# A change to a kernel

A Trainium2 kernel in Tile for eight cores. Each change is traced through the code before it is run; then its result is given, and at the end why.

## The inputs

From the reference program:

~~~python
kernel_name = 'mk_prb_d1_jaxref_r8_c1e1c4'
~~~

The reference program's inputs, by name, type and shape, before any split over the cores:

~~~text
L0_attn_x: bfloat16 [4, 512, 128]
L0_attn_Wq: bfloat16 [128, 128]
L0_attn_Wk: bfloat16 [128, 128]
L0_attn_Wv: bfloat16 [128, 128]
L0_attn_Wo: bfloat16 [128, 128]
L0_attn_W_down_kv: bfloat16 [128, 32]
L0_attn_W_up_k: bfloat16 [32, 128]
L0_attn_W_up_v: bfloat16 [32, 128]
L0_ffn_Wr: bfloat16 [8, 128]
L0_ffn_br: bfloat16 [8]
L0_ffn_W1: bfloat16 [8, 512, 128]
L0_ffn_b1: bfloat16 [8, 512]
L0_ffn_W2: bfloat16 [8, 128, 512]
L0_ffn_b2: bfloat16 [8, 128]
L0_ffn_ln_w: bfloat16 [128]
L0_ffn_ln_b: bfloat16 [128]
~~~

## The kernel

This version passes the check below.

~~~python
import numpy as np
import ml_dtypes
import concourse.bass as bass
import concourse.tile as tile
from concourse import mybir
from concourse.libnrt import PhysicalAddress
from concourse.replica_groups import get_dma_mask_from_physical
from concourse.libnrt import logical_to_physical_core_id
F32 = mybir.dt.float32
BF16 = mybir.dt.bfloat16
ALU = mybir.AluOpType
ACTF = mybir.ActivationFunctionType
C_DECAY = 0.01 * 0.01
NH = 16
E = 8
def input_shard_spec():
    return {"L0_attn_x": (("core_a", "core_b"), None, None)}
def _tables():
    u = np.arange(256)
    c = C_DECAY
    pos = np.exp(c * u)
    neg = np.exp(-c * u)
    rows = np.concatenate([pos, neg])[None, :].astype(np.float32)
    scale = 1.0 / (np.sqrt(np.float32(128.0)) + 1e-8)
    p = np.arange(128)
    cst = np.zeros((128, 260), np.float32)
    for t in (0, 1):
        v = 128 * t + p
        f = pos if t == 0 else neg
        d = np.exp(-c * np.abs(v[:, None] - v[None, :]))
        cst[:, 128 * t:128 * t + 128] = d / (f[v][:, None] * f[v][None, :])
    for q in range(128):
        cst[q, 256 + (q % 32) // 8] = scale
    return rows, cst
def kernel(tc, ins, outs):
    nc = tc.nc
    out = outs[0]
    rows_np, cst_np = _tables()
    rows_d = nc.inline_tensor(rows_np)
    cst_d = nc.inline_tensor(cst_np)
    id_d = nc.inline_tensor(np.eye(128).astype(ml_dtypes.bfloat16))
    ET = mybir.EngineType
    with (
        tc.sbuf_pool(name="c", bufs=1) as cp,
        tc.sbuf_pool(name="w", bufs=2) as wp,
        tc.psum_pool(name="big", bufs=3) as pbig,
        tc.psum_pool(name="sm", bufs=2) as psm,
        tc.manual_schedule(engines={ET.PE, ET.DVE, ET.Activation, ET.Pool, ET.SP}),
    ):
        def S(shape, dt, name):
            return cp.tile(shape, dt, name=name)
        def PF(name):
            return psm.tile([128, 512], F32, name=name, tag="sm")
        def PB(name):
            return psm.tile([128, 512], BF16, name=name, tag="sm")
        V, A, G, T, Y = nc.vector, nc.scalar, nc.gpsimd, nc.tensor, nc.sync
        x_bf = S([128, 4, 128], BF16, "x_bf")
        dec = S([128, 512], F32, "dec")
        ident = S([128, 128], BF16, "ident")
        cst = S([128, 260], F32, "cst")
        diag = cst[:, 0:256]
        mask4 = cst[:, 256:260]
        wr = S([8, 128], BF16, "wr")
        W1T = [S([128, 1, 2048], BF16, "W1Ta"), S([128, 1, 2048], BF16, "W1Tb")]
        W2T = [S([128, 4, 512], BF16, "W2Ta"), S([128, 4, 512], BF16, "W2Tb")]
        b1 = S([128, 128], BF16, "b1")
        wqkv = S([128, 4, 128], BF16, "wqkv")
        wd = S([128, 32], BF16, "wd")
        wu = S([32, 256], BF16, "wu")
        br = S([128, 8], BF16, "br")
        lnw = S([128, 128], BF16, "lnw")
        lnb = S([128, 128], BF16, "lnb")
        b2 = S([128, 128], BF16, "b2")
        zb = S([128, 512], BF16, "zb")
        ones = S([128, 128], BF16, "ones")
        mhalf = S([128, 4], F32, "mhalf")
        eps = S([128, 1], F32, "eps")
        junk = S([128, 1], F32, "junk")
        vA = S([128, 4, NH, 9], BF16, "vA")
        gat = [S([128, 8, 128], BF16, "gat0"), S([128, 8, 128], BF16, "gat1")]
        w1v = ins["L0_ffn_W1"].rearrange("e f h -> (e f) h")
        w2v = ins["L0_ffn_W2"].rearrange("e h f -> (e h) f")
        def row(nm, n):
            return ins[nm].rearrange("(o e) -> o e", o=1).to_broadcast([128, n])
        V.memset(eps[:], 1e-5)
        V.memset(zb[:], 0.0)
        V.memset(b2[:], 0.0)
        Y.dma_start(out=x_bf[:], in_=ins["L0_attn_x"][0].rearrange("(a p) d -> p a d", p=128))
        Y.dma_start(out=W1T[0][:], in_=w1v[0:2048, :], transpose=True)
        A.dma_start(out=ident[:], in_=id_d[:, :])
        A.activation(junk[:], eps[:], ACTF.Sqrt)
        b1v = ins["L0_ffn_b1"].rearrange("e (c f) -> (e c) f", f=128)
        for g in range(2, 4):
            A.dma_start(out=b1[32 * g:32 * g + 32, :], in_=b1v)
        A.dma_start(out=wqkv[:, 1, :], in_=ins["L0_attn_Wk"][:, :])
        A.dma_start(out=wqkv[:, 2, :], in_=ins["L0_attn_Wv"][:, :])
        for g in range(2):
            G.dma_start(out=b1[32 * g:32 * g + 32, :], in_=b1v)
        G.dma_start(out=wr[:], in_=ins["L0_ffn_Wr"][:, :])
        G.dma_start(out=wd[:], in_=ins["L0_attn_W_down_kv"][:, :])
        G.dma_start(out=wu[:, 0:128], in_=ins["L0_attn_W_up_k"][:, :])
        G.dma_start(out=wu[:, 128:256], in_=ins["L0_attn_W_up_v"][:, :])
        G.memset(ones[:], 1.0)
        G.memset(mhalf[:], -0.5)
        G.dma_start(out=br[:], in_=row("L0_ffn_br", 8))
        G.dma_start(out=cst[:], in_=cst_d[:, :])
        G.memset(vA[:], 1.0)
        hv = V.snap(V.partition_id() % 2)
        Y.dma_start(out=dec[:], in_=rows_d[0:1, :].to_broadcast([128, 512]))
        Y.dma_start(out=W1T[1][:], in_=w1v[2048:4096, :], transpose=True)
        Y.dma_start(out=W2T[0][:], in_=w2v[0:512, :], transpose=True)
        Y.dma_start(out=W2T[1][:], in_=w2v[512:1024, :], transpose=True)
        def own(hr, t):
            return x_bf[:, bass.ds(hr * 2 + t, 1), :]
        def oth(hr, t):
            return x_bf[:, bass.ds((1 - hr) * 2 + t, 1), :]
        wps = pbig.tile([128, 1024], F32, name="wps", tag="big")
        for i in range(9):
            T.matmul(wps[:, 0:512], zb[:, 0:128], zb[:], start=True, stop=True)
        ht = T.snap(T.partition_id() % 2)
        st = S([128, 4, 6], F32, "st")
        mv = S([128, 4, 2], F32, "mv")
        ve = S([128, 4], F32, "ve")
        rstd = S([128, 4], F32, "rstd")
        xn = S([128, 4, 128], BF16, "xn")
        xnT = S([128, 512], BF16, "xnT")
        for t in range(2):
            V.bn_stats(st[:, t:t + 1, :], own(hv, t))
        for t in range(2):
            V.bn_aggr(mv[:, t, :], st[:, t, :])
        A.activation(ve[:, 0:2], mv[:, 0:2, 1], ACTF.Sqrt, bias=eps[:])
        A.dma_start(out=wqkv[:, 0, :], in_=ins["L0_attn_Wq"][:, :])
        V.reciprocal(rstd[:, 0:2], ve[:, 0:2])
        for t in range(2):
            V.tensor_scalar(xn[:, t:t + 1, :], own(hv, t), mv[:, t, 0:1], rstd[:, t:t + 1], ALU.subtract, ALU.mult)
        gT = S([128, E, 4, 256], BF16, "gT")
        hps = {}
        def up_tile(e):
            hps[e] = pbig.tile([128, 4, 256], F32, name="hp", tag="big")
        def up_bias(e, first):
            for k in range(2):
                for m in range(2):
                    g = 32 * (2 * k + m)
                    r = g + (e + k) * 4 + 2 * m
                    st_ = first or k == 1
                    T.matmul(hps[e + k][:, 2 * m:2 * m + 2, :], b1[g:g + 32, :], ident[g:g + 32, r:r + 2].unsqueeze(2).to_broadcast([32, 2, 256]), start=st_, stop=not st_)
        def up_mm(e, first):
            for c in range(4):
                f0 = (e % 4) * 512 + c * 128
                T.matmul(hps[e][:, c, :], W1T[e // 4][:, 0, f0:f0 + 128], xnT[:, 0:256], start=(first and c % 2 == 0), stop=(not first and c % 2 == 1))
        def gelu(e):
            A.activation(gT[:, e, :, :], hps[e][:], ACTF.Gelu)
        psn = PB("ps_n")
        for t in range(2):
            T.transpose(psn[:, t * 128:(t + 1) * 128], xn[:, t, :], ident[:])
        V.tensor_copy(xnT[:, 0:256], psn[:, 0:256])
        up_tile(0)
        up_tile(1)
        up_bias(0, True)
        up_mm(0, False)
        up_mm(1, False)
        gelu(0)
        gelu(1)
        for t in range(2):
            V.bn_stats(st[:, 2 + t:3 + t, :], oth(hv, t))
        for t in range(2):
            V.bn_aggr(mv[:, 2 + t, :], st[:, 2 + t, :])
        V.tensor_scalar_add(ve[:, 2:4], mv[:, 2:4, 1], 1e-5)
        G.tensor_tensor(rstd[:, 2:4], ve[:, 2:4], mhalf[:, 0:2], ALU.pow)
        G.dma_start(out=b2[0:8, :], in_=ins["L0_ffn_b2"][:, :])
        G.dma_start(out=lnb[:], in_=row("L0_ffn_ln_b", 128))
        G.dma_start(out=lnw[:], in_=row("L0_ffn_ln_w", 128))
        G.dma_start(out=wqkv[:, 3, :], in_=ins["L0_attn_Wo"][:, :])
        hg = G.snap(G.partition_id() % 2)
        wrT = S([128, 8], BF16, "wrT")
        xT = S([128, 256], BF16, "xT")
        psx = PB("ps_x")
        T.transpose(psx[:, 256:264], wr[:], ident[0:8, 0:8])
        for t in range(2):
            T.transpose(psx[:, t * 128:(t + 1) * 128], own(ht, t), ident[:])
        sT = S([128, 128], BF16, "sT")
        aT = S([32, 128], BF16, "aT")
        mkv = S([128, 256], BF16, "mkv")
        pss = PF("ps_s")
        T.matmul(pss[:, 0:128], wqkv[:, 1, :], ident[:], start=True, stop=False)
        T.matmul(pss[:, 0:128], wqkv[:, 2, :], ident[:], start=False, stop=True)
        V.tensor_copy(wrT[:], psx[:, 256:264])
        V.tensor_copy(xT[:], psx[:, 0:256])
        V.tensor_copy(sT[:], pss[:, 0:128])
        up_tile(2)
        up_mm(2, True)
        for t in range(2):
            V.tensor_scalar(xn[:, 2 + t:3 + t, :], oth(hv, t), mv[:, 2 + t, 0:1], rstd[:, 2 + t:3 + t], ALU.subtract, ALU.mult)
        Sm = S([128, 8], F32, "Sm")
        lg = S([128, 2, 8], F32, "lg")
        lt = S([128, 2, 8], F32, "lt")
        mx = S([128, 2, 8], F32, "mx")
        dd = S([128, 2], F32, "dd")
        th = S([128, 2], F32, "th")
        w2 = S([128, 2], F32, "w2")
        cw = S([128, 8, 2], F32, "cw")
        up_tile(3)
        up_bias(2, False)
        psa = PF("ps_a")
        T.matmul(psa[0:32, 0:128], wd[:], sT[:], start=True, stop=True)
        V.tensor_copy(aT[:], psa[0:32, 0:128])
        rps = PF("rps")
        T.matmul(rps[:, 0:8], ones[:], wrT[:], start=True, stop=True)
        for a in range(2):
            T.matmul(rps[:, 8 + a * 8:16 + a * 8], xT[:, a * 128:(a + 1) * 128], wrT[:], start=True, stop=True)
        V.tensor_copy(Sm[:], rps[:, 0:8])
        for a in range(2):
            V.scalar_tensor_tensor(lt[:, a, :], Sm[:], mv[:, a, 0:1], rps[:, 8 + a * 8:16 + a * 8], ALU.mult, ALU.subtract, reverse1=True)
        for a in range(2):
            V.scalar_tensor_tensor(lg[:, a, :], lt[:, a, :], rstd[:, a:a + 1], br[:], ALU.mult, ALU.add)
        gelu(2)
        up_mm(3, False)
        gelu(3)
        pst = PB("ps_t")
        for t in range(2):
            T.transpose(pst[:, t * 128:(t + 1) * 128], xn[:, 2 + t, :], ident[:])
        V.tensor_copy(xnT[:, 256:512], pst[:, 0:256])
        psm_ = PF("ps_m")
        T.matmul(psm_[:, 0:256], aT[:], wu[:], start=True, stop=True)
        V.tensor_copy(mkv[:], psm_[:, 0:256])
        up_tile(4)
        up_mm(4, True)
        for a in range(2):
            V.max(mx[:, a, :], lg[:, a, :])
        V.tensor_sub(dd[:], mx[:, :, 0], mx[:, :, 1])
        qsb = S([128, 2, 256], BF16, "qsb")
        qm = S([128, 2, 4, 256], BF16, "qm")
        qps = PF("qps")
        T.matmul(qps[:, 0:256], wqkv[:, 0, :], xnT[:, 0:256], start=True, stop=True)
        kT = S([128, 512], BF16, "kT")
        kps = PF("kps")
        T.matmul(kps[:], mkv[:, 0:128], xnT[:], start=True, stop=True)
        dself = dec[:].rearrange("p (b u) -> p b u", b=4)[:, 0::3, :]
        V.tensor_tensor(qsb[:, 0, :].rearrange("p (b u) -> p b u", b=2), qps[:, 0:256].rearrange("p (b u) -> p b u", b=2), dself, ALU.mult)
        V.tensor_tensor(qsb[:, 1, :], qps[:, 0:256], dec[:, bass.ds(hv * 256, 256)], ALU.mult)
        V.tensor_tensor(kT[:, 0:256].rearrange("p (b u) -> p b u", b=2), kps[:, 0:256].rearrange("p (b u) -> p b u", b=2), dself, ALU.mult)
        V.scalar_tensor_tensor(kT[:, 256:512], kps[:, 256:512], float(np.exp(-C_DECAY * 256.0)), dec[:, bass.ds((1 - hv) * 256, 256)], ALU.mult, ALU.mult)
        up_tile(5)
        up_bias(4, False)
        gelu(4)
        up_mm(5, False)
        gelu(5)
        up_tile(6)
        up_mm(6, True)
        for j in range(4):
            V.tensor_scalar(qm[:, :, j, :], qsb[:], mask4[:, j:j + 1], None, ALU.mult)
        vps = PF("vps")
        for t in range(4):
            T.matmul(vps[:, t * 128:(t + 1) * 128], xnT[:, t * 128:(t + 1) * 128], mkv[:, 128:256], start=True, stop=True)
        up_tile(7)
        up_bias(6, False)
        gelu(6)
        up_mm(7, False)
        A.activation(th[:], dd[:], ACTF.Tanh, scale=0.5)
        gelu(7)
        V.tensor_copy(vA[:, :, :, 0:8], vps[:].rearrange("p (t h d) -> p t h d", t=4, h=NH))
        V.tensor_scalar(w2[:], th[:], -0.5, 0.5, ALU.mult, ALU.add)
        for a in range(2):
            V.tensor_scalar(lt[:, a, :], lg[:, a, :], mx[:, a, 1:2], w2[:, a:a + 1], ALU.is_ge, ALU.mult)
            V.tensor_scalar(cw[:, :, a], lg[:, a, :], mx[:, a, 0:1], th[:, a:a + 1], ALU.is_ge, ALU.mult)
        V.tensor_add(cw[:], cw[:], lt[:].rearrange("p a e -> p e a"))
        acc = S([128, 2, 128], F32, "acc")
        xnf = S([128, 2, 128], F32, "xnf")
        xlb = S([128, 2, 128], F32, "xlb")
        for a in range(2):
            G.tensor_scalar(xnf[:, a:a + 1, :], own(hg, a), mv[:, a, 0:1], rstd[:, a:a + 1], ALU.subtract, ALU.mult)
        for a in range(2):
            G.tensor_tensor(xlb[:, a:a + 1, :], own(hg, a), lnb[:].unsqueeze(1), ALU.add)
        for a in range(2):
            G.memset(gat[a][:], 0.0)
        base = S([128, 2, 128], F32, "base")
        fin = [S([128, 128], BF16, "fin0"), S([128, 128], BF16, "fin1")]
        oT = S([128, 2, 128], BF16, "oT")
        yps, tmps = {}, {}
        def moe_down(e):
            if e % 2 == 0:
                yps[e // 2] = psm.tile([128, 4, 128], F32, name="yp", tag="sm")
            yp = yps[e // 2]
            for a in range(2):
                T.matmul(yp[:, (e % 2) * 2 + a, :], ident[:, e:e + 1].to_broadcast([128, 128]), b2[:], start=True, stop=False)
                for c in range(4):
                    T.matmul(yp[:, (e % 2) * 2 + a, :], gT[:, e, c, a * 128:(a + 1) * 128], W2T[e // 4][:, c, (e % 4) * 128:(e % 4 + 1) * 128], start=False, stop=(c == 3))
        def moe_add(k, first=False):
            tmp = wp.tile([128, 4, 128], F32, name="tmp", tag="tmp")
            V.tensor_tensor(tmp[:], yps[k][:], cw[:, 2 * k:2 * k + 2, :].rearrange("p e a -> p (e a)").unsqueeze(2).to_broadcast([128, 4, 128]), ALU.mult)
            for q in range(2):
                G.tensor_tensor(acc[:], xnf[:] if first and q == 0 else acc[:], tmp[:, 2 * q:2 * q + 2, :], ALU.add)
        st2 = S([128, 2, 6], F32, "st2")
        mv2 = S([128, 2, 2], F32, "mv2")
        ve2 = S([128, 2], F32, "ve2")
        rs2 = S([128, 2], F32, "rs2")
        def moe_stats():
            for a in range(2):
                V.bn_stats(st2[:, a, :], acc[:, a, :])
            for a in range(2):
                V.bn_aggr(mv2[:, a, :], st2[:, a, :])
            V.tensor_scalar_add(ve2[:], mv2[:, :, 1], 1e-12)
            G.tensor_tensor(rs2[:], ve2[:], mhalf[:, 0:2], ALU.pow)
        def moe_base():
            V.scalar_tensor_tensor(base[:, 0, :], acc[:, 0, :], mv2[:, 0, 0:1], lnw[:], ALU.subtract, ALU.mult)
            V.scalar_tensor_tensor(base[:, 0, :], base[:, 0, :], rs2[:, 0:1], xlb[:, 0, :], ALU.mult, ALU.add)
            G.tensor_scalar(base[:, 1, :], acc[:, 1, :], mv2[:, 1, 0:1], rs2[:, 1:2], ALU.subtract, ALU.mult)
            G.tensor_tensor(base[:, 1, :], base[:, 1, :], lnw[:], ALU.mult)
            G.tensor_tensor(base[:, 1, :], base[:, 1, :], xlb[:, 1, :], ALU.add)
        tiles = []
        for a in range(2):
            n = [(a, 2, 0), (a, 2, 1), (a, 3, 0), (a, 3, 1), (a, 1 - a, 0), (a, 1 - a, 1)]
            d = [(a, a, 0), (a, a, 1)]
            tiles += [n[0], n[1], n[2], n[3], d[0], n[4], d[1], n[5]]
        NT = len(tiles)
        sps, exs, ops = {}, {}, {}
        def scores(i):
            a, kt, gp = tiles[i]
            var = 1 if kt >= 2 else 0
            sp = pbig.tile([128, 2, 4, 128], F32, name="sp", tag="big")
            sps[i] = sp
            for gg in range(2):
                g = gp * 2 + gg
                T.matmul(sp[:, gg, :, :], kT[32 * g:32 * g + 32, kt * 128:(kt + 1) * 128], qm[32 * g:32 * g + 32, var, :, a * 128:(a + 1) * 128], start=True, stop=True)
            if kt == a:
                V.tensor_tensor(sp[:].rearrange("p g j u -> p (g j) u"), sp[:].rearrange("p g j u -> p (g j) u"), diag[:, a * 128:(a + 1) * 128].unsqueeze(1).to_broadcast([128, 8, 128]), ALU.mult)
        def expo(i):
            ex = wp.tile([128, 8, 128], BF16, name="ex", tag="ex", bufs=4)
            exs[i] = ex
            A.activation(ex[:], sps[i][:].rearrange("p g j u -> p (g j) u"), ACTF.Exp)
        def av(i):
            a, kt, gp = tiles[i]
            if i % 8 == 0:
                ops[a] = PF("op")
            for hh in range(8):
                head = gp * 8 + hh
                T.matmul(ops[a][:, head * 9:head * 9 + 9], exs[i][:, hh, :], vA[:, kt, head, :], start=(i % 8 == 0 and hh == 0), stop=(i % 8 == 7 and hh == 7))
        rcs, ons = {}, {}
        def fin1(a):
            ov = ops[a][:, 0:144].rearrange("p (h d) -> p h d", d=9)
            rc = wp.tile([128, NH, 1], F32, name="rc", tag="rc")
            V.reciprocal(rc[:], ov[:, :, 8:9])
            on = wp.tile([128, NH, 8], BF16, name="on", tag="on")
            V.tensor_tensor(on[:], ov[:, :, 0:8], rc[:].to_broadcast([128, NH, 8]), ALU.mult)
            ons[a] = on
        def fin2(a):
            ps = PB("ps_ot")
            T.transpose(ps[:, 0:128], ons[a][:].rearrange("p h d -> p (h d)"), ident[:])
            V.tensor_copy(oT[:, a, :], ps[:, 0:128])
        def fin3(a):
            ps = PF("ps_f")
            T.matmul(ps[:, 0:128], oT[:, a, :], wqkv[:, 3, :], start=True, stop=True)
            V.tensor_add(fin[a][:], ps[:, 0:128], base[:, a, :])
        outv = out.rearrange("b s d -> (b s) d").rearrange("(r a p) d -> a p r d", r=8, p=128)
        def gather(cc, a):
            recv = cc.sems[a]
            for arm in tc.SwitchCoreId([ET.Pool]):
                rank = arm.logical % 8
                dst = arm.logical - rank
                me = arm.pa.phys
                dphys = logical_to_physical_core_id(dst, arm.node_id_4)
                dpa = PhysicalAddress.from_phys(dphys, node_id=arm.node_id_4)
                mask = get_dma_mask_from_physical(me, dphys)
                cc.remote_dma(gat[a][:, rank, :], fin[a][:], remote_sem=recv, pid=dpa.pnc, routing_id=dpa.rid, dma_engine_mask=mask)
                if rank == 0:
                    tot = 0
                    for r in range(8):
                        tot += bin(get_dma_mask_from_physical(logical_to_physical_core_id(dst + r, arm.node_id_4), dphys)).count("1")
                    cc.wait_inc(recv, tot, acquire=[gat[a][:]])
            Y.dma_start(out=outv[a], in_=gat[a][:])
        def warm(a, n):
            for _ in range(n):
                T.matmul(ops[a][:, 256:512], zb[:, 0:128], zb[:, 0:256], start=False, stop=False)
        with tc.collective(replica_groups=[list(range(8))], shared_outs=[gat[0][:], gat[1][:]], sems=2) as cc:
            scores(0)
            moe_down(0)
            scores(1)
            moe_down(1)
            scores(2)
            moe_add(0, True)
            moe_down(2)
            moe_down(3)
            moe_add(1)
            expo(0)
            expo(1)
            expo(2)
            for k in range(7):
                a = k // 4
                scores(2 * k + 3)
                if k < 6:
                    scores(2 * k + 4)
                av(2 * k)
                if k < 4:
                    moe_down(4 + k)
                else:
                    warm(a, 4)
                if k == 4:
                    fin2(0)
                    moe_stats()
                if k == 5:
                    moe_base()
                    fin3(0)
                warm(a, 2)
                av(2 * k + 1)
                if k == 1:
                    moe_add(2)
                if k == 3:
                    fin1(0)
                    moe_add(3)
                if k == 6:
                    gather(cc, 0)
                expo(2 * k + 3)
                if k < 6:
                    expo(2 * k + 4)
            av(14)
            av(15)
            fin1(1)
            fin2(1)
            fin3(1)
            gather(cc, 1)
~~~

## The check

Each version is built for the chip and then run in the instruction-level simulator with its race detector on. The run must end, and the outputs must be finite and agree with the reference within bounds. A version can fail by a data race, a semaphore race, a deadlock, NaN or inf, wrong values, a read of memory that it has not written, or a refusal by the build. The simulator fills memory that was never written with NaN and refuses most reads of bytes that still belong to an earlier tile. Tile gives a tile its slot at its first write; tiles of one tag take their slots in the order in which the code first writes them, while other ready work may be reordered; a deadlock over slots is found when the kernel is built.

## Change 1, to the kernel above

~~~diff
--- before.py
+++ after.py
@@ -77,7 +77,7 @@
         eps = S([128, 1], F32, "eps")
         junk = S([128, 1], F32, "junk")
         vA = S([128, 4, NH, 9], BF16, "vA")
-        gat = [S([128, 8, 128], BF16, "gat0"), S([128, 8, 128], BF16, "gat1")]
+        gat = [nc.dram_tensor("gat%d" % a, [8, 128, 128], BF16) for a in range(2)]
         w1v = ins["L0_ffn_W1"].rearrange("e f h -> (e f) h")
         w2v = ins["L0_ffn_W2"].rearrange("e h f -> (e h) f")
         def row(nm, n):
@@ -115,9 +115,9 @@
         def oth(hr, t):
             return x_bf[:, bass.ds((1 - hr) * 2 + t, 1), :]
         wps = pbig.tile([128, 1024], F32, name="wps", tag="big")
-        for i in range(9):
+        ht = T.snap(T.partition_id() % 2)
+        for i in range(8):
             T.matmul(wps[:, 0:512], zb[:, 0:128], zb[:], start=True, stop=True)
-        ht = T.snap(T.partition_id() % 2)
         st = S([128, 4, 6], F32, "st")
         mv = S([128, 4, 2], F32, "mv")
         ve = S([128, 4], F32, "ve")
@@ -271,8 +271,6 @@
             G.tensor_scalar(xnf[:, a:a + 1, :], own(hg, a), mv[:, a, 0:1], rstd[:, a:a + 1], ALU.subtract, ALU.mult)
         for a in range(2):
             G.tensor_tensor(xlb[:, a:a + 1, :], own(hg, a), lnb[:].unsqueeze(1), ALU.add)
-        for a in range(2):
-            G.memset(gat[a][:], 0.0)
         base = S([128, 2, 128], F32, "base")
         fin = [S([128, 128], BF16, "fin0"), S([128, 128], BF16, "fin1")]
         oT = S([128, 2, 128], BF16, "oT")
@@ -351,7 +349,7 @@
             ps = PF("ps_f")
             T.matmul(ps[:, 0:128], oT[:, a, :], wqkv[:, 3, :], start=True, stop=True)
             V.tensor_add(fin[a][:], ps[:, 0:128], base[:, a, :])
-        outv = out.rearrange("b s d -> (b s) d").rearrange("(r a p) d -> a p r d", r=8, p=128)
+        outv = out.rearrange("b s d -> (b s d)").rearrange("(r a q) -> a r q", r=8, a=2)
         def gather(cc, a):
             recv = cc.sems[a]
             for arm in tc.SwitchCoreId([ET.Pool]):
@@ -361,17 +359,17 @@
                 dphys = logical_to_physical_core_id(dst, arm.node_id_4)
                 dpa = PhysicalAddress.from_phys(dphys, node_id=arm.node_id_4)
                 mask = get_dma_mask_from_physical(me, dphys)
-                cc.remote_dma(gat[a][:, rank, :], fin[a][:], remote_sem=recv, pid=dpa.pnc, routing_id=dpa.rid, dma_engine_mask=mask)
+                cc.remote_dma(gat[a][rank, :, :], fin[a][:], remote_sem=recv, pid=dpa.pnc, routing_id=dpa.rid, dma_engine_mask=mask)
                 if rank == 0:
                     tot = 0
                     for r in range(8):
                         tot += bin(get_dma_mask_from_physical(logical_to_physical_core_id(dst + r, arm.node_id_4), dphys)).count("1")
-                    cc.wait_inc(recv, tot, acquire=[gat[a][:]])
-            Y.dma_start(out=outv[a], in_=gat[a][:])
+                    cc.wait_inc(recv, tot, acquire=[gat[a][:, :, :]])
+            Y.dma_start(out=outv[a], in_=gat[a].rearrange("r p d -> r (p d)"))
         def warm(a, n):
             for _ in range(n):
                 T.matmul(ops[a][:, 256:512], zb[:, 0:128], zb[:, 0:256], start=False, stop=False)
-        with tc.collective(replica_groups=[list(range(8))], shared_outs=[gat[0][:], gat[1][:]], sems=2) as cc:
+        with tc.collective(replica_groups=[list(range(8))], shared_outs=[gat[0][:, :, :], gat[1][:, :, :]], sems=2) as cc:
             scores(0)
             moe_down(0)
             scores(1)
~~~

### Trace

1. The diff, in order.
- `gat` changes from two SBUF tiles [128, 8, 128] BF16 to two DRAM tensors "gat0" and "gat1", [8, 128, 128] BF16.
- `ht = T.snap(...)` moves above the warm-up loop, and the loop drops from nine matmuls to eight (PSUM tile `wps`, tag "big").
- The two `G.memset(gat[a][:], 0.0)` are removed.
- `outv` becomes [a, r, q].
- In `gather`, the remote destination becomes `gat[a][rank, :, :]`, the acquire `gat[a][:, :, :]`, and the output DMA source `gat[a].rearrange("r p d -> r (p d)")`.
- `shared_outs` names the DRAM tensors.

2. Warm-up matmuls. Does dropping one leave `wps` unwritten or change an accumulation? Trips 0, 3 and 7 each write columns 0:512 with `start=True, stop=True`. That is 512 fp32 = 2048 bytes, one whole bank, and each trip is its own group. No line reads `wps`, and its slot in "big" is still taken at the first trip, before `hp`. Operand `zb` is still memset by `V.memset(zb[:], 0.0)`. This closes.

3. `ht`. Its first use is `own(ht, t)` in the transposes into `psx`, far below both the old and the new place. It is a value on the tensor queue produced through `snap`, and an earlier definition cannot go stale. This closes.

4. Output index arithmetic. `out` flattens to 8·2·128·128 = 262144 elements. Before, `(r a p) d` put row r, half a, partition p at r·32768 + a·16384 + p·128 + d. Now `(r a q)` with r=8, a=2 gives q = 16384, at r·32768 + a·16384 + q. The source `r (p d)` has q = p·128 + d. For r=0, a=0 the range is 0..16383; for r=4, a=1 it starts at 147456; for r=7, a=1 it ends at 262143. Both sides are [8, 16384] BF16, if `out` keeps the dtype that the passing DMA already wrote. The mapping matches.

5. Remote destination. `gat[a][rank, :, :]` is [128, 128], and `fin[a]` is [128, 128] BF16. For rank 3 the destination starts at element 49152, and each of 128 rows is one 256-byte run. Is a remote write into HBM possible? The Trainium skill's page on debugging hangs speaks of a remote DMA into HBM, so the kind of transfer exists. The eight slices are disjoint, so no two senders overlap.

6. Semaphores. `recv = cc.sems[a]` still gives one semaphore per half. The total is still the sum of mask bits from the eight senders, and the masks depend only on the physical cores. A wait for half 0 cannot be met by half 1. `cc.wait_inc(recv, tot, acquire=[...])` stays in the rank 0 arm. Could the output DMA on rank 0 run ahead of this Pool wait? The acquire names the same tensor that `Y.dma_start` reads, which is the line that ties them. How a plain DRAM tensor is followed by the dependency tracker is not shown, so no fault is asserted there.

7. The removed memsets. They ran on every core, since Pool code outside the switch has no rank condition. What went with them? In SBUF they were the first write of each tile, and they also gave every byte of `gat` the value 0.0. For rank 0 their loss is harmless: ranks 0 through 7 write slices 0 through 7, covering 8·16384 elements, and the wait precedes the read.

8. Who writes `gat` on ranks 1 through 7? The sender computes `dst = arm.logical - rank`. For logical 0, dst is 0; for logical 3, dst = 3 − 3 = 0; for logical 7, dst = 0. Every remote write therefore lands in core 0's copy. No other line stores to `gat`: the DRAM declaration carries no initial data, unlike `inline_tensor`.

9. Who reads it there? `Y.dma_start(out=outv[a], in_=gat[a]...)` stands after the switch, at the indentation of the `for arm` line, so it is issued on all eight cores. On rank 3, `gat[0]` has 131072 elements, none ever written, and the DMA copies them all into that core's `out`; `gat[1]` does the same later. Before the change the same copies moved the memset zeros, which were finite. Can the wait close it? Only `if rank == 0` holds one, and on other ranks no data arrives anyway.

10. What those bytes hold. Memory never written is NaN in the simulator, so ranks 1 to 7 have NaN in the source of their output DMA. The bytes belong to no earlier tile, so the refusal of old-tile reads does not apply. A pass would need the other ranks' outputs to be left out of the finiteness test. The old zeros there also could not equal a full reference, so the comparison of values perhaps looks at core 0 alone, and that line is not printed.

11. Other neighbours. Pool loses two memsets between the `xlb` additions and the MoE additions; no later Pool instruction consumed them other than `gather`. SBUF shrinks by 2·2048 bytes per partition. `fin[a]` is still written by `fin3(a)` before `gather(cc, a)`.

12. Weighing. Core 0's data path, indices and semaphore counts hold. The fault that occurs on every schedule is the unconditional output DMA on ranks 1 to 7, whose source lost its only local initialiser. The forecast is NaN in the outputs of the non-root cores, with some chance that only core 0 is examined.

Verdict before the run: it produces NaN or inf (chance of passing: 39 in 100).

### Result

The version produced NaN or inf.

~~~text
concourse.bass_interp.WorkerFailure: Worker process crashed during simulation: 3 (exit code 1), 4 (exit code 1)
Worker 3 raised bass_rust.NonfiniteError: gat0 has 131072 nan elements, 100%
(The other workers' errors are in this exception's `raised`, and on stderr.)
~~~

## Trying a fix

Steps 9 and 10 found this fault. Worker 3 names `gat0`: its 131072 NaN elements, 100%, are all 8·128·128 of that tensor. Worker 4 also exited; its text is not shown. `gat1` has the same gap, so a repair zeroes both locally before the collective.

~~~diff
--- before.py
+++ after.py
@@ -111,4 +111,7 @@
         Y.dma_start(out=W2T[0][:], in_=w2v[0:512, :], transpose=True)
         Y.dma_start(out=W2T[1][:], in_=w2v[512:1024, :], transpose=True)
+        for a in range(2):
+            for k in range(2):
+                Y.dma_start(out=gat[a][4 * k:4 * k + 4, :, :].rearrange("r p d -> p r d"), in_=zb[:].rearrange("p (r d) -> p r d", r=4))
         def own(hr, t):
             return x_bf[:, bass.ds(hr * 2 + t, 1), :]
~~~

Four DMAs copy 65536 zeros each from `zb`, covering both DRAM tensors on every core, so the output DMA reads finite bytes again. No tile is added. The new risk is order: the zeros must land in core 0's copy before the peers write it. That rests on `shared_outs` following earlier writes to a DRAM tensor as it did the memsets; if it does not, a race or wrong values appear. Chance of passing: 77 in 100.

The patched version passed the check.

The run confirms that zeros from `zb` in both DRAM tensors close the fault, and that the detector found no race between them and the peers' writes; the patched version was not run on a chip. The patch cures the fault: every core has a local writer again. Core 0's result does not rest on the zeros, since the eight pushes overwrite all of them before its read; they serve the copies that the other cores read. It gives up the change's saving of that initialisation, now four DMAs on the sync queue. No run tested the `gat1` half alone.

## Why change 1 failed

The rule that decides the case is the check's own statement that memory never written is NaN: each core's copy of a buffer needs a writer on that core, or a push that reaches it, before a read that all cores issue. Before the change the two `G.memset(gat[a][:], 0.0)` calls supplied that writer.

On a chip only the checker objects: core 0's eight slices are all written before its read, and the other cores would copy out leftover bytes in place of equally meaningless zeros.

The trace in hindsight. Steps 8 to 10 decided it. The counts that steps 4 and 11 rest on also hold: 262144 elements in `out`, offset 147456 for r=4, a=1, and 4096 bytes per partition freed. One wording needs correcting: step 6 speaks of "this Pool wait". By default `cc.wait_inc` executes nothing and holds no engine; it declares the count, and this core's later reads and writes of the buffer in `acquire` wait for it. Step 6's conclusion, that the acquire ties the output DMA to the count, stands.

The failing run settles the doubt of step 10 whether other ranks are examined: a core other than 0 stopped at its own copy of the buffer. The message names `gat0`, not `out`, so step 10's condition for a pass is too weak: leaving the other ranks' outputs out of the finiteness test would not have been enough. The patched version keeps the same indices, remote destination and acquire and passes, which settles the doubts in steps 5 and 6 for the simulator. Step 10's remark on which cores' values are compared concerns a line that is not printed, but the passing runs, with zeros in the outputs of ranks 1 to 7, support it.

To carry over. When the memset of a gather buffer goes, whether or not the buffer also moves to DRAM, check on each rank who writes it before any read issued outside the rank condition, not only on the receiving rank.
